# A change to a kernel

A Trainium2 kernel in Tile for eight cores. Each change is traced through the code before it is run; then its result is given, and at the end why.

## The inputs

From the reference program:

~~~python
kernel_name = 'mk_decoder_postln_d1_seqx_r8_4e7def'
~~~

The reference program's inputs, by name, type and shape, before any split over the cores:

~~~text
x: bfloat16 [128, 64, 128]
ctx_1024: bfloat16 [128, 64, 128]
L0_attn_Wq: bfloat16 [128, 128]
L0_attn_bq: bfloat16 [128]
L0_attn_Wk: bfloat16 [128, 128]
L0_attn_bk: bfloat16 [128]
L0_attn_Wv: bfloat16 [128, 128]
L0_attn_bv: bfloat16 [128]
L0_attn_Wg: bfloat16 [128, 128]
L0_attn_bg: bfloat16 [128]
L0_attn_Wo: bfloat16 [128, 128]
L0_attn_bo: bfloat16 [128]
L0_attn_gamma: bfloat16 [128]
L0_attn_beta: bfloat16 [128]
L0_xattn_wq_w: bfloat16 [128, 128]
L0_xattn_wq_b: bfloat16 [128]
L0_xattn_wk_w: bfloat16 [128, 128]
L0_xattn_wk_b: bfloat16 [128]
L0_xattn_wv_w: bfloat16 [128, 128]
L0_xattn_wv_b: bfloat16 [128]
L0_xattn_wo_w: bfloat16 [128, 128]
L0_xattn_wo_b: bfloat16 [128]
L0_ffn_w_qkv: bfloat16 [128, 384]
L0_ffn_w_o: bfloat16 [128, 128]
L0_ffn_g1: bfloat16 [128]
L0_ffn_b1: bfloat16 [128]
L0_ffn_wg: bfloat16 [128, 8]
L0_ffn_w1: bfloat16 [8, 128, 512]
L0_ffn_bb1: bfloat16 [8, 512]
L0_ffn_w2: bfloat16 [8, 512, 128]
L0_ffn_bb2: bfloat16 [8, 128]
L0_ffn_g2: bfloat16 [128]
L0_ffn_b2: bfloat16 [128]
~~~

## The kernel

This version passes the check below.

~~~python
import math
import ml_dtypes
import numpy as np
from concourse import mybir
BF = mybir.dt.bfloat16
F32 = mybir.dt.float32
ACTF = mybir.ActivationFunctionType
ALU = mybir.AluOpType
AX = mybir.AxisListType
NT = 1024
RS8 = 1.0 / math.sqrt(8.0)
NS = 4
W = NT // NS
NB = 16 // NS
NTI = 8 // NS
NG = 4 // NS
OFFS = [0, 5, 10, 15]
LNEXP = "natural_log_exp_and_others"
GELU = "gelu_apprx_tanh_and_others"
def input_shard_spec():
    ax = ("core_a", "core_b", "hbm")
    return {"x": (ax, None, None), "ctx_1024": (ax, None, None)}
def tables():
    p = np.arange(128)
    q = np.arange(64)
    ident = np.eye(128)
    cen = np.eye(128) - 1.0 / 128
    ones = np.full((128, 128), 1.0 / 128)
    one1 = np.ones((128, 64))
    cmask = (q[None, :] >= (p % 64)[:, None]).astype(np.float64)
    cb = np.concatenate([ident, cen, ones, one1, cmask], axis=1).astype(ml_dtypes.bfloat16)
    maskj = ((p[:, None] % 32) // 8 == np.arange(4)[None, :]).astype(np.float64)
    d = q[None, :] - (p % 64)[:, None]
    ret = np.where(d >= 0, np.power(0.99, np.maximum(d, 0)) * RS8, 0.0)
    eps = np.full((128, 1), 1e-5)
    cf = np.concatenate([maskj, ret, eps], axis=1).astype(np.float32)
    return cb, cf
def kernel(tc, ins, outs):
    nc = tc.nc
    cb_np, cf_np = tables()
    cb_d = nc.inline_tensor(cb_np, name="cb_tab")
    cf_d = nc.inline_tensor(cf_np, name="cf_tab")
    V, S, T, G, SP = nc.vector, nc.scalar, nc.tensor, nc.gpsimd, nc.sync
    with (
        tc.sbuf_pool(name="const", bufs=1) as cp,
        tc.sbuf_pool(name="act", bufs=1) as ap_,
        tc.sbuf_pool(name="work", bufs=2) as wp,
    ):
        def after(inst, earlier):
            for e in earlier:
                tc.add_manual_dep(inst, e.name, mybir.DependencyInfo(mybir.DependencyClass.NoSync, mybir.DependencyReason.DATA), reason="order")
        acts = []
        def table(name):
            i = S.preload_act_table_set(name)
            after(getattr(i, "ins", i), acts)
            acts.clear()
            return getattr(i, "ins", i)
        def actq(**kw):
            i = S.activation(**kw)
            acts.append(getattr(i, "ins", i))
            return acts[-1]
        S.preload_act_table_set("sigmoid_and_others")
        xin = ap_.tile([128, 8, 128], BF, name="xin")
        cin = ap_.tile([128, 8, 128], BF, name="cin")
        cb = cp.tile([128, cb_np.shape[1]], BF, name="cb")
        cf = cp.tile([128, cf_np.shape[1]], F32, name="cf")
        xv = ins["x"].rearrange("b s d -> (b s) d").rearrange("(t p) d -> p t d", p=128)
        cv = ins["ctx_1024"].rearrange("b s d -> (b s) d").rearrange("(t p) d -> p t d", p=128)
        def wload(eng, key, shape=None, src=None, name=None):
            a = ins[key]
            t = cp.tile(shape or list(a.shape), BF, name=name or key)
            eng.dma_start(out=t[:], in_=src if src is not None else a[:, :])
            return t
        vec1 = ["L0_attn_bv", "L0_attn_bg", "L0_attn_bk", "L0_attn_bq", "L0_attn_gamma", "L0_attn_beta", "L0_attn_bo"]
        vec2 = ["L0_xattn_wq_b", "L0_xattn_wk_b", "L0_xattn_wv_b", "L0_xattn_wo_b", "L0_ffn_g1", "L0_ffn_b1"]
        rows1 = cp.tile([32, 128], BF, name="rows1")
        rows2 = cp.tile([32, 128], BF, name="rows2")
        SP.dma_start(out=xin[:, 0:4, :], in_=xv[:, 0:4, :])
        S.dma_start(out=cb[:], in_=cb_d[:, :])
        SP.dma_start(out=xin[:, 4:8, :], in_=xv[:, 4:8, :])
        wk = wload(S, "L0_attn_Wk")
        wq = wload(SP, "L0_attn_Wq")
        S.dma_start(out=cf[:], in_=cf_d[:, :])
        wv = wload(SP, "L0_attn_Wv")
        wg = wload(S, "L0_attn_Wg")
        for i, v in enumerate(vec1):
            G.dma_start(out=rows1[i:i + 1, :], in_=ins[v].rearrange("(o d) -> o d", o=1))
        x_wk = wload(SP, "L0_xattn_wk_w")
        x_wv = wload(SP, "L0_xattn_wv_w")
        SP.dma_start(out=cin[:], in_=cv)
        wo = wload(SP, "L0_attn_Wo")
        x_wq = wload(SP, "L0_xattn_wq_w")
        x_wo = wload(SP, "L0_xattn_wo_w")
        for i, v in enumerate(vec2):
            G.dma_start(out=rows2[i:i + 1, :], in_=ins[v].rearrange("(o d) -> o d", o=1))
        f_qkv = wload(SP, "L0_ffn_w_qkv")
        f_wo = wload(SP, "L0_ffn_w_o")
        f_wg = wload(SP, "L0_ffn_wg")
        f_bb2 = wload(SP, "L0_ffn_bb2")
        f_bb1 = wload(SP, "L0_ffn_bb1")
        w1 = wload(SP, "L0_ffn_w1", [128, 8, 512], ins["L0_ffn_w1"].rearrange("e d f -> d e f"))
        w2 = wload(SP, "L0_ffn_w2", [128, 8, 4, 128], ins["L0_ffn_w2"].rearrange("e (p c) d -> p e c d", c=4))
        g2b = cp.tile([128, 128], BF, name="g2b")
        b2b = cp.tile([128, 128], BF, name="b2b")
        for t, k in ((g2b, "L0_ffn_g2"), (b2b, "L0_ffn_b2")):
            SP.dma_start(out=t[:], in_=ins[k][:].partition_broadcast(128))
        ID = cb[:, 0:128]
        CEN = cb[:, 128:256]
        ONE = cb[:, 256:384]
        ONE1 = cb[0:1, 384:448]
        MSK = cb[:, 448:512]
        MJ = [cf[:, j:j + 1] for j in range(4)]
        RET = cf[:, 4:68]
        EPS = cf[:, 68:69]
        vx1 = ap_.tile([128, 16, 8, 32], BF, name="vx1")
        vx2 = ap_.tile([128, 16, 8, 18], BF, name="vx2")
        vx3 = ap_.tile([128, 16, 8, 18], BF, name="vx3")
        V.memset(vx1[:], 0.0)
        for v in (vx2, vx3):
            V.memset(v[:], 0.0)
            for h2 in range(2):
                G.memset(v[64 * h2:64 * h2 + 64, :, :, 9 * h2 + 8:9 * h2 + 9], 1.0)
        mhalf = cp.tile([128, 8], F32, name="mhalf")
        V.memset(mhalf[:], -0.5)
        psum = tc.psum_pool(name="psA", bufs=3)
        pp = psum.__enter__()
        def mi(n=512, dt=F32):
            return pp.tile([128, n], dt, name="mi", tag="mi", bufs=3)
        def zct():
            return pp.tile([128, W], F32, name="zc", tag="zc", bufs=2)
        def sc():
            return pp.tile([128, 512], F32, name="sc", tag="sc", bufs=3)
        def big(name):
            return ap_.tile([128, NT], BF, name=name)
        xT, cT, qT, kT, k2T, oT, x1T, x2T, gT, nT, hT = [
            big(n) for n in ("xT", "cT", "qT", "kT", "k2T", "oT", "x1T", "x2T", "gT", "nT", "hT")]
        qm = ap_.tile([128, 4, NT], BF, name="qm")
        pT = ap_.tile([128, 8, NT], BF, name="pT")
        osb = ap_.tile([128, 8, 128], BF, name="osb")
        rall = ap_.tile([128, 8, 32], F32, name="rall")
        cols1 = cp.tile([128, 32], F32, name="cols1")
        cols2 = cp.tile([128, 32], F32, name="cols2")
        colsb = cp.tile([128, 2, 32], BF, name="colsb")
        bb1c = cp.tile([128, 4, 8], F32, name="bb1c")
        cbias = cp.tile([128, 2], F32, name="cbias")
        woc = cp.tile([128, 128], BF, name="woc")
        fwoc = cp.tile([128, 128], BF, name="fwoc")
        xw = {n: cp.tile([128, 128], BF, name="xw" + n) for n in "qkvo"}
        def col(v):
            if v in vec1:
                i = vec1.index(v)
                return cols1[:, i:i + 1]
            i = vec2.index(v)
            return cols2[:, i:i + 1]
        def colb(v):
            if v in vec1:
                i = vec1.index(v)
                return colsb[:, 0, i:i + 1]
            i = vec2.index(v)
            return colsb[:, 1, i:i + 1]
        def hs(st):
            return slice(st * W, st * W + W)
        def h5(hf):
            return slice(hf * 512, hf * 512 + 512)
        def transpose_in(src, dst, st, ev):
            pt = mi(1024, BF)
            for t in range(NTI):
                T.transpose(pt[:, t * 128:(t + 1) * 128], src[:, st * NTI + t, :], ID)
            ev(dst[:, hs(st)], pt[:, 0:W])
        def vcopy(o, i):
            V.tensor_copy(out=o, in_=i)
        def scopy(o, i):
            S.activation(out=o, in_=i, func=ACTF.Copy)
        def proj(lhsT, rhsT, st):
            pt = mi()
            T.matmul(pt[:, 0:W], lhsT=lhsT, rhs=rhsT[:, hs(st)], start=True, stop=True)
            return pt[:, 0:W]
        def vadd(dst, pt, st, bias):
            if bias is None:
                V.tensor_copy(out=dst[:, hs(st)], in_=pt)
            else:
                V.tensor_scalar(out=dst[:, hs(st)], in0=pt, scalar1=bias, scalar2=None, op0=ALU.add)
        def qmask(st):
            for j in range(4):
                V.tensor_scalar(out=qm[:, j, hs(st)], in0=qT[:, hs(st)], scalar1=MJ[j], scalar2=None, op0=ALU.mult)
        def vproj(srcT, wvt, st, brow=None):
            pt = mi()
            pv = pt[:, 0:W].rearrange("p (b x) -> p b x", b=NB)
            wr = wvt.rearrange("p (a h e) -> p a h e", h=2, e=8)
            if brow is not None:
                br = brow.rearrange("p (a h e) -> p a h e", h=2, e=8)
                for h2 in range(2):
                    T.matmul(pv[64 * h2:64 * h2 + 64].rearrange("p b (a e) -> p b a e", e=8), lhsT=ONE1,
                             rhs=br[:, :, h2, :].unsqueeze(1).to_broadcast([1, NB, 8, 8]),
                             start=True, stop=False, tile_position=(0, 64 * h2))
            for h2 in range(2):
                for bi in range(NB):
                    b = st * NB + bi
                    T.matmul(pv[64 * h2:64 * h2 + 64, bi, :], lhsT=srcT[:, b * 64:b * 64 + 64],
                             rhs=wr[:, :, h2, :], start=brow is None, stop=brow is None or bi == NB - 1, tile_position=(0, 64 * h2))
            return pt[:, 0:W]
        def vevac(pt, vx, st, w, engs):
            pv = pt.rearrange("p (b a e) -> p b a e", b=NB, a=8)
            for h2 in range(2):
                r = slice(64 * h2, 64 * h2 + 64)
                engs[h2](vx[r, st * NB:st * NB + NB, :, h2 * w:h2 * w + 8], pv[r])
        def scores(kT_, g4, g):
            pt = sc()
            r = slice(32 * g, 32 * g + 32)
            pv = pt[:].rearrange("p (jj b q) -> p jj b q", jj=2, b=4)
            for bi in range(4):
                b = g4 * 4 + bi
                cs = slice(b * 64, b * 64 + 64)
                for h2 in range(2):
                    T.matmul(pv[64 * h2:64 * h2 + 64, :, bi, :], lhsT=kT_[r, cs], rhs=qm[r, h2::2, cs],
                             start=True, stop=True, tile_position=(32 * g, 64 * h2))
            return pt
        def pdst(g4, g):
            return pT[:, 2 * g:2 * g + 2, g4 * 256:(g4 + 1) * 256]
        def ln_tail(zc, bias, dst, st):
            sq = wp.tile([128, W], BF, name=f"sq{st}")
            if bias is None:
                S.activation(out=sq[:], in_=zc[:], func=ACTF.Square)
            else:
                S.activation(out=sq[:], in_=zc[:], func=ACTF.Square, bias=bias)
            yield
            pv = mi()
            T.matmul(pv[:, 0:W], lhsT=ONE, rhs=sq[:], start=True, stop=True)
            lnv = wp.tile([128, W], F32, name=f"lnv{st}")
            S.activation(out=lnv[:], in_=pv[:, 0:W], func=ACTF.Ln, bias=EPS)
            yield
            rs = wp.tile([128, W], F32, name=f"rs{st}")
            S.activation(out=rs[:], in_=lnv[:], func=ACTF.Exp, scale=-0.5)
            yield
            if bias is None:
                V.tensor_tensor(out=dst[:, hs(st)], in0=zc[:], in1=rs[:], op=ALU.mult)
            else:
                V.scalar_tensor_tensor(out=dst[:, hs(st)], in0=zc[:], scalar=bias, in1=rs[:], op0=ALU.add, op1=ALU.mult)
            yield
        def prep1():
            pr = mi(1024, BF)
            T.transpose(pr[:, 0:len(vec1)], rows1[0:len(vec1), :], ID[0:len(vec1), 0:len(vec1)])
            V.tensor_copy(out=cols1[:, 0:len(vec1)], in_=pr[:, 0:len(vec1)])
            V.tensor_copy(out=colsb[:, 0, 0:len(vec1)], in_=pr[:, 0:len(vec1)])
        def prep_k():
            for nm, src in (("k", x_wk), ("v", x_wv)):
                pt = mi()
                T.matmul(pt[:, 0:128], lhsT=src[:], rhs=ID, start=True, stop=True)
                S.activation(out=xw[nm][:], in_=pt[:, 0:128], func=ACTF.Copy)
            pr = mi(1024, BF)
            T.transpose(pr[:, 0:len(vec2)], rows2[0:len(vec2), :], ID[0:len(vec2), 0:len(vec2)])
            V.tensor_copy(out=cols2[:, 0:len(vec2)], in_=pr[:, 0:len(vec2)])
            V.tensor_copy(out=colsb[:, 1, 0:len(vec2)], in_=pr[:, 0:len(vec2)])
        def center(src, dst):
            sm = cp.tile([128, 1], F32, name="sm", tag="sm", bufs=2)
            V.tensor_reduce(out=sm[:], in_=src[:], axis=AX.X, op=ALU.add)
            V.tensor_scalar(out=sm[:], in0=sm[:], scalar1=1.0 / 128, scalar2=None, op0=ALU.mult)
            V.tensor_scalar(out=dst[:], in0=src[:], scalar1=sm[:], scalar2=None, op0=ALU.subtract)
        def prep_o():
            center(wo, woc)
            pt = mi()
            T.matmul(pt[:, 0:1], lhsT=CEN, rhs=colb("L0_attn_bo"), start=True, stop=True)
            V.tensor_copy(out=cbias[:, 0:1], in_=pt[:, 0:1])
        def prep_q():
            pt = mi()
            T.matmul(pt[:, 0:128], lhsT=x_wq[:], rhs=ID, start=True, stop=True)
            S.activation(out=xw["q"][:], in_=pt[:, 0:128], func=ACTF.Copy)
            pt = mi()
            T.matmul(pt[:, 0:128], lhsT=x_wo[:], rhs=CEN, start=True, stop=True)
            S.activation(out=xw["o"][:], in_=pt[:, 0:128], func=ACTF.Copy)
            pt = mi()
            T.matmul(pt[:, 0:1], lhsT=CEN, rhs=colb("L0_xattn_wo_b"), start=True, stop=False)
            T.matmul(pt[:, 0:1], lhsT=xw["o"][:], rhs=colb("L0_xattn_wv_b"), start=False, stop=True)
            V.tensor_copy(out=cbias[:, 1:2], in_=pt[:, 0:1])
        def prep_f():
            center(f_wo, fwoc)
            pr = mi(1024, BF)
            for c in range(4):
                T.transpose(pr[:, c * 8:c * 8 + 8], f_bb1[0:8, c::4], ID[0:8, 0:8])
            V.tensor_copy(out=bb1c[:], in_=pr[:, 0:32].rearrange("p (c e) -> p c e", c=4))
        def stage_gate(st):
            pt = proj(wg[:], xT, st)
            actq(out=gT[:, hs(st)], in_=pt, func=ACTF.Sigmoid, bias=col("L0_attn_bg"))
        def ctx_kv(st):
            transpose_in(cin, cT, st, vcopy)
            pt = proj(xw["k"][:], cT, st)
            vadd(k2T, pt, st, col("L0_xattn_wk_b"))
            yield
            vevac(vproj(cT, xw["v"][:], st), vx2, st, 9, (scopy, vcopy))
            yield
        def softmax_pv(vx, st, rbase):
            for tp in range(NTI // 2):
                po = mi()
                pov = po[:, 0:288].rearrange("p (t a w) -> p t a w", t=2, a=8)
                for ti in range(2):
                    t = st * NTI + tp * 2 + ti
                    for bb in range(2):
                        b = 2 * t + bb
                        for pr_ in range(8):
                            T.matmul(pov[64 * bb:64 * bb + 64, ti, pr_, :], lhsT=pT[:, pr_, b * 64:b * 64 + 64],
                                     rhs=vx[:, b, pr_, :], start=True, stop=True, tile_position=(0, 64 * bb))
                pw = po[:, 0:288].rearrange("p (x w) -> p x w", w=9)
                t0 = st * NTI + tp * 2
                r = rall[:, rbase + t0 // 2, :]
                V.reciprocal(out=r, in_=pw[:, :, 8])
                V.tensor_tensor(out=osb[:, t0:t0 + 2, :].rearrange("p t (h e) -> p (t h) e", e=8),
                                in0=pw[:, :, 0:8], in1=r.unsqueeze(2).to_broadcast([128, 32, 8]), op=ALU.mult)
                yield
            pt = mi(1024, BF)
            for ti in range(NTI):
                T.transpose(pt[:, ti * 128:(ti + 1) * 128], osb[:, st * NTI + ti, :], ID)
            V.tensor_copy(out=oT[:, hs(st)], in_=pt[:, 0:W])
            yield
        def attn_softmax(kT_, vx, st, rbase, causal):
            for g4 in range(st * NG, st * NG + NG):
                for g in range(4):
                    pt = scores(kT_, g4, g)
                    S.activation(out=pdst(g4, g), in_=pt[:].rearrange("p (x n) -> p x n", x=2), func=ACTF.Exp, scale=RS8)
                    if causal:
                        o = pdst(g4, g).rearrange("p x (b q) -> p x b q", q=64)
                        V.tensor_tensor(out=o, in0=o, in1=MSK.unsqueeze(1).unsqueeze(1).to_broadcast([128, 2, 4, 64]), op=ALU.mult)
                    yield
            yield from softmax_pv(vx, st, rbase)
        def stream(st):
            vadd(kT, proj(wk[:], xT, st), st, col("L0_attn_bk"))
            vadd(qT, proj(wq[:], xT, st), st, col("L0_attn_bq"))
            yield
            qmask(st)
            vevac(vproj(xT, wv[:], st, rows1[0:1, :]), vx1, st, 8, (scopy, scopy))
            yield
            for g4 in range(st * NG, st * NG + NG):
                for g in range(4):
                    pt = scores(kT, g4, g)
                    o = pdst(g4, g).rearrange("p x (b q) -> p x b q", q=64)
                    mk = RET.unsqueeze(1).unsqueeze(1).to_broadcast([128, 2, 4, 64])
                    if g == 1:
                        tmp = wp.tile([128, 512], BF, name=f"sraw{st}")
                        S.activation(out=tmp[:], in_=pt[:], func=ACTF.Copy)
                        G.tensor_tensor(out=o, in0=tmp[:].rearrange("p (x b q) -> p x b q", x=2, b=4), in1=mk, op=ALU.mult)
                    else:
                        V.tensor_tensor(out=o, in0=pt[:].rearrange("p (x b q) -> p x b q", x=2, b=4), in1=mk, op=ALU.mult)
                    yield
            po = mi()
            vf = vx1[:].rearrange("p b (a r) w -> p b a (r w)", r=2)
            for bi in range(NB):
                b = st * NB + bi
                for par in range(2):
                    for a in range(4):
                        T.matmul(po[32 * a:32 * a + 32, bi * 64:bi * 64 + 64], lhsT=vf[:, b, a, 16 * par:16 * par + 32],
                                 rhs=pT[:, 2 * a + par, b * 64:b * 64 + 64], start=(par == 0), stop=(par == 1),
                                 tile_position=(0, 32 * a))
            S.activation(out=oT[:, hs(st)], in_=po[:, 0:W], func=ACTF.Copy)
            yield
            zc = zct()
            T.matmul(zc[:], lhsT=CEN, rhs=oT[:, hs(st)], start=True, stop=True)
            yield from ln_tail(zc, None, nT, st)
            V.tensor_scalar(out=nT[:, hs(st)], in0=nT[:, hs(st)], scalar1=col("L0_attn_gamma"), scalar2=col("L0_attn_beta"),
                            op0=ALU.mult, op1=ALU.add)
            V.tensor_tensor(out=nT[:, hs(st)], in0=nT[:, hs(st)], in1=gT[:, hs(st)], op=ALU.mult)
            zc = zct()
            T.matmul(zc[:], lhsT=CEN, rhs=xT[:, hs(st)], start=True, stop=False)
            T.matmul(zc[:], lhsT=woc[:], rhs=nT[:, hs(st)], start=False, stop=True)
            yield
            yield from ln_tail(zc, cbias[:, 0:1], x1T, st)
            vadd(qT, proj(xw["q"][:], x1T, st), st, col("L0_xattn_wq_b"))
            qmask(st)
            yield
            yield from attn_softmax(k2T, vx2, st, 0, False)
            zc = zct()
            T.matmul(zc[:], lhsT=CEN, rhs=x1T[:, hs(st)], start=True, stop=False)
            T.matmul(zc[:], lhsT=xw["o"][:], rhs=oT[:, hs(st)], start=False, stop=True)
            yield
            yield from ln_tail(zc, cbias[:, 1:2], x2T, st)
            vadd(kT, proj(f_qkv[:, 128:256], x2T, st), st, None)
            vadd(qT, proj(f_qkv[:, 0:128], x2T, st), st, None)
            yield
            qmask(st)
            vevac(vproj(x2T, f_qkv[:, 256:384], st), vx3, st, 9, (scopy, vcopy))
            yield
            yield from attn_softmax(kT, vx3, st, 4, True)
            zc = zct()
            T.matmul(zc[:], lhsT=CEN, rhs=x2T[:, hs(st)], start=True, stop=False)
            T.matmul(zc[:], lhsT=fwoc[:], rhs=oT[:, hs(st)], start=False, stop=True)
            yield
            yield from ln_tail(zc, None, nT, st)
            V.tensor_scalar(out=hT[:, hs(st)], in0=nT[:, hs(st)], scalar1=col("L0_ffn_g1"), scalar2=col("L0_ffn_b1"),
                            op0=ALU.mult, op1=ALU.add)
            yield
        wr_ = ap_.tile([128, 8, 8], F32, name="wr")
        wT = ap_.tile([8, 8, 128], BF, name="wT")
        def tcols(st, t):
            return slice(st * 512 + t, st * 512 + 512, 4)
        def router(st):
            pl = mi()
            plv = pl[:, 0:32].rearrange("p (t e) -> p t e", e=8)
            for t in range(4):
                T.matmul(plv[:, t, :], lhsT=hT[:, tcols(st, t)], rhs=f_wg[:], start=True, stop=True)
            lg = wp.tile([128, 4, 8], F32, name="lg")
            ex = wp.tile([128, 4, 8], F32, name="ex")
            mk = wp.tile([128, 4, 8], F32, name="mk")
            s8 = wp.tile([128, 4, 8], F32, name="s8")
            wrb = wp.tile([128, 4, 8], BF, name="wrb")
            sm = wp.tile([128, 4], F32, name="smr")
            bc = [128, 4, 8]
            V.tensor_copy(out=lg[:], in_=plv)
            for t in range(4):
                V.max(out=s8[:, t, :], in_=lg[:, t, :])
            V.tensor_tensor(out=mk[:], in0=lg[:], in1=s8[:, :, 1:2].to_broadcast(bc), op=ALU.is_ge)
            V.tensor_tensor(out=lg[:], in0=lg[:], in1=s8[:, :, 0:1].to_broadcast(bc), op=ALU.subtract)
            actq(out=ex[:], in_=lg[:], func=ACTF.Exp)
            yield
            V.tensor_tensor(out=ex[:], in0=ex[:], in1=mk[:], op=ALU.mult)
            V.tensor_reduce(out=sm[:], in_=ex[:], axis=AX.X, op=ALU.add)
            V.reciprocal(out=sm[:], in_=sm[:])
            w = wr_[:, st * 4:st * 4 + 4, :]
            V.tensor_tensor(out=w, in0=ex[:], in1=sm[:].unsqueeze(2).to_broadcast(bc), op=ALU.mult)
            V.tensor_copy(out=wrb[:], in_=w)
            pw8 = mi(1024, BF)
            for t in range(4):
                T.transpose(pw8[0:8, t * 128:(t + 1) * 128], wrb[:, t, :], ID)
            V.tensor_copy(out=wT[:, st * 4:st * 4 + 4, :], in_=pw8[0:8, 0:512].rearrange("p (t n) -> p t n", t=4))
            yield
        prep1()
        for st in range(NS):
            transpose_in(xin, xT, st, vcopy if st % 2 == 0 else scopy)
        for st in range(NS):
            stage_gate(st)
        table(LNEXP)
        def side():
            for _ in range(2 if NS == 4 else 6):
                yield
            prep_k()
            yield
            prep_o()
            yield
            yield from ctx_kv(0)
            prep_q()
            yield
            for st in range(1, NS):
                yield from ctx_kv(st)
            prep_f()
            yield
        done = set()
        def run(st):
            yield from stream(st)
            done.add(st)
            hf = st // (NS // 2)
            if all(i in done for i in range(hf * (NS // 2), (hf + 1) * (NS // 2))):
                yield from router(hf)
        gens = [(run(st), OFFS[st]) for st in range(NS)] + [(side(), 0)]
        step = 0
        live = list(gens)
        while live:
            for item in list(live):
                if step >= item[1] and next(item[0], "end") == "end":
                    live.remove(item)
            step += 1
        psum.__exit__(None, None, None)
        acc = ap_.tile([128, 8, 128], F32, name="acc")
        xb = ap_.tile([128, 8, 128], BF, name="xb")
        fin = ap_.tile([128, 8, 128], BF, name="fin")
        u = ap_.tile([128, 8, 128], F32, name="u")
        every = [ap_.tile([128, 8, 512], BF, name=f"every{i}") for i in range(2)]
        ov = outs[0].rearrange("b s d -> (b s) d").rearrange("(r h p t) d -> h p r (t d)", r=8, h=2, p=128)
        with (
            tc.psum_pool(name="psM", bufs=2, reuse_waits="tile") as pm,
            tc.psum_pool(name="psY", bufs=3, reuse_waits="tile") as py_,
            tc.psum_pool(name="psX", bufs=1, reuse_waits="tile") as px,
        ):
            tg = table(GELU)
            def base(st):
                pb = px.tile([128, 512], F32, name="pb", tag="px")
                for ti in range(4):
                    o = pb[:, ti * 128:(ti + 1) * 128]
                    T.matmul(o, lhsT=hT[:, tcols(st, ti)], rhs=ID, start=True, stop=False)
                    T.matmul(o, lhsT=wT[:, st * 4 + ti, :], rhs=f_bb2[:], start=False, stop=True)
                V.tensor_copy(out=acc[:, st * 4:st * 4 + 4, :], in_=pb[:].rearrange("p (t d) -> p t d", t=4))
            def xbase(st):
                pt = px.tile([128, 1024], BF, name="ptx", tag="px")
                for t in range(4):
                    T.transpose(pt[:, t * 128:(t + 1) * 128], x2T[:, tcols(st, t)], ID)
                V.tensor_tensor(out=xb[:, st * 4:st * 4 + 4, :], in0=pt[:, 0:512].rearrange("p (t d) -> p t d", t=4),
                                in1=b2b[:].unsqueeze(1).to_broadcast([128, 4, 128]), op=ALU.add)
            def mm1(e, c, st, h1):
                pt = pm.tile([128, 1024], F32, name="pm", tag="pm")
                halves = (0, 1) if st is None else (st,)
                for hf in halves:
                    T.matmul(pt[:, h5(hf)], lhsT=w1[:, e, c::4], rhs=hT[:, h5(hf)], start=True, stop=True)
                sl = slice(0, 1024) if st is None else h5(st)
                actq(out=h1[:, c, sl], in_=pt[:, sl], func=ACTF.Gelu_apprx_tanh, bias=bb1c[:, c, e:e + 1])
                if e == 0:
                    after(acts[-1], [tg])
            def mm2(e, t8, h1, pyt, k):
                st, t = t8 // 4, t8 % 4
                o = pyt[:, k * 128:(k + 1) * 128]
                for c in range(4):
                    T.matmul(o, lhsT=h1[:, c, tcols(st, t)], rhs=w2[:, e, c, :], start=(c == 0), stop=(c == 3))
            def comb(e, t8, pyt, k):
                V.scalar_tensor_tensor(out=acc[:, t8, :], in0=pyt[:, k * 128:(k + 1) * 128], scalar=wr_[:, t8, e:e + 1],
                                       in1=acc[:, t8, :], op0=ALU.mult, op1=ALU.add)
            def pytile():
                return py_.tile([128, 512], F32, name="py", tag="py")
            st6 = ap_.tile([128, 8, 6], F32, name="st6")
            mv = ap_.tile([128, 2, 8, 2], F32, name="mv")
            rs = ap_.tile([128, 2, 8], F32, name="rs2")
            def stats(src, i, tl):
                for t in tl:
                    V.bn_stats(out=st6[:, t, :], in_=src[:, t, :])
                for t in tl:
                    V.bn_aggr(out=mv[:, i, t, :], in_=st6[:, t, :])
            def rstd(i, tl, act):
                sl = slice(tl[0], tl[-1] + 1)
                if act:
                    after(actq(out=rs[:, i, sl], in_=mv[:, i, sl, 1], func=ACTF.Ln, bias=EPS), [tl_])
                    S.activation(out=rs[:, i, sl], in_=rs[:, i, sl], func=ACTF.Exp, scale=-0.5)
                else:
                    G.tensor_scalar(out=rs[:, i, sl], in0=mv[:, i, sl, 1], scalar1=1e-5, scalar2=None, op0=ALU.add)
                    G.tensor_tensor(out=rs[:, i, sl], in0=rs[:, i, sl], in1=mhalf[:, sl], op=ALU.pow)
            def final(tl, act):
                stats(acc, 0, tl)
                rstd(0, tl, act)
                for t in tl:
                    V.scalar_tensor_tensor(out=u[:, t, :], in0=acc[:, t, :], scalar=mv[:, 0, t, 0:1], in1=g2b[:],
                                           op0=ALU.subtract, op1=ALU.mult)
                yield
                for t in tl:
                    V.scalar_tensor_tensor(out=u[:, t, :], in0=u[:, t, :], scalar=rs[:, 0, t:t + 1], in1=xb[:, t, :],
                                           op0=ALU.mult, op1=ALU.add)
                stats(u, 1, tl)
                rstd(1, tl, act)
                yield
                for t in tl:
                    V.tensor_scalar(out=fin[:, t, :], in0=u[:, t, :], scalar1=mv[:, 1, t, 0:1], scalar2=rs[:, 1, t:t + 1],
                                    op0=ALU.subtract, op1=ALU.mult)
                yield
            def send(st):
                with tc.collective(replica_groups=[list(range(8))], shared_outs=[every[st][:]], sems=1) as cc:
                    (recv,) = cc.sems
                    cc.remote_dma_broadcast_einops(every[st][:], fin[:, st * 4:st * 4 + 4, :].rearrange("p t d -> p (t d)"),
                                                   remote_sem=recv, repeat="R p f -> S p R f")
                    cc.wait_inc(recv, 16, acquire=[every[st][:]])
                for i in range(2):
                    (SP, S)[i].dma_start(out=ov[st, :, i * 4:i * 4 + 4], in_=every[st][:, i * 4:i * 4 + 4, :])
            units = [(e, None) for e in range(6)] + [(6, 0), (7, 0), (6, 1), (7, 1)]
            prev = None
            def second(prev, c):
                if prev is None:
                    return
                e, st, h1 = prev
                if st is None:
                    if c % 2 == 0:
                        prev_py[0] = pytile()
                    for k in range(2):
                        t8 = c * 2 + k
                        kk = (c % 2) * 2 + k
                        mm2(e, t8, h1, prev_py[0], kk)
                        comb(e, t8, prev_py[0], kk)
                else:
                    if c == 0:
                        prev_py[0] = pytile()
                    mm2(e, st * 4 + c, h1, prev_py[0], c)
                    comb(e, st * 4 + c, prev_py[0], c)
            prev_py = [None]
            h1s = {}
            pend = None
            base(0)
            base(1)
            fA = None
            for ui, (e, st) in enumerate(units):
                h1 = wp.tile([128, 4, 1024], BF, name="h1", tag="h1", bufs=3)
                for c in range(4):
                    mm1(e, c, st, h1)
                    second(prev, c)
                    if fA is not None:
                        if next(fA, "done") == "done":
                            fA = None
                            send(0)
                prev = (e, st, h1)
                if ui == 1:
                    xbase(0)
                    xbase(1)
                if ui == 8:
                    fA = final([0, 1, 2, 3], False)
            tl_ = table(LNEXP)
            for c in range(4):
                second(prev, c)
                if fA is not None and next(fA, "done") == "done":
                    fA = None
                    send(0)
            for _ in final([4, 5, 6, 7], True):
                pass
            send(1)
~~~

## The check

Each version is built for the chip and then run in the instruction-level simulator with its race detector on. The run must end, and the outputs must be finite and agree with the reference within bounds. A version can fail by a data race, a semaphore race, a deadlock, NaN or inf, wrong values, a read of memory that it has not written, or a refusal by the build. The simulator fills memory that was never written with NaN and refuses most reads of bytes that still belong to an earlier tile. Tile gives a tile its slot at its first write; tiles of one tag take their slots in the order in which the code first writes them, while other ready work may be reordered; a deadlock over slots is found when the kernel is built.

## Change 1, to the kernel above

~~~diff
--- before.py
+++ after.py
@@ -9,6 +9,8 @@
 AX = mybir.AxisListType
 NT = 1024
 RS8 = 1.0 / math.sqrt(8.0)
+ET_ = mybir.EngineType
+MANUAL = {ET_.PE, ET_.Activation, ET_.DVE}
 NS = 4
 W = NT // NS
 NB = 16 // NS
@@ -450,11 +452,12 @@
         gens = [(run(st), OFFS[st]) for st in range(NS)] + [(side(), 0)]
         step = 0
         live = list(gens)
-        while live:
-            for item in list(live):
-                if step >= item[1] and next(item[0], "end") == "end":
-                    live.remove(item)
-            step += 1
+        with tc.manual_schedule(engines=MANUAL):
+            while live:
+                for item in list(live):
+                    if step >= item[1] and next(item[0], "end") == "end":
+                        live.remove(item)
+                step += 1
         psum.__exit__(None, None, None)
         acc = ap_.tile([128, 8, 128], F32, name="acc")
         xb = ap_.tile([128, 8, 128], BF, name="xb")
~~~

### Trace

1. Hunk 1 adds `ET_ = mybir.EngineType` and `MANUAL = {ET_.PE, ET_.Activation, ET_.DVE}`; it touches no buffer. Hunk 2 puts the loop that drives `gens` inside `with tc.manual_schedule(engines=MANUAL):`. Loop body, shapes, tags and pools stay the same. The affected work is everything from `stream`, `router` and `side` on TensorE, ScalarE and VectorE, with PSUM tags `mi` (3 slots), `sc` (3) and `zc` (2).

2. Names: `mybir` is imported above the new lines, and `ET_` is defined before `MANUAL`. Neither name clashes with `tl_` or `wr_`. The body of `manual_schedule` is not printed; its name and its engine set say that these three engines keep the order in which the code issues. GpSimd and SyncE are outside the set. The rest follows from that reading.

3. PSUM space: `mi` [128,512] F32 is 2 KiB, or [128,1024] BF also 2 KiB, so 3 banks. `sc` takes 3 banks. `zc` is [128,256] F32, 1 KiB padded to a bank, so 2 banks. The sum is 8 of 8 and is unchanged.

4. Question: with a fixed order on three engines, can a tile be held while its owner's remaining work stands behind a request for the same tag? In this kernel a tile must be held across a `yield` for this to matter. `sc`: `scores` and the reader of `pt` sit in one segment before the `yield`. `mi`: in `ln_tail` `pv` is written and read by the `Ln` before its `yield`; in `softmax_pv` `po` is consumed by the reciprocal and the multiply before the `yield`; in `router` `plv` is copied out before it. In `prep_q` three `mi` tiles are taken, each evacuated at once. These two tags cannot be held by an owner that needs a later place in the queue.

5. `zc` is different. `zc = zct()` is written by a matmul, and its last reader is the VectorE multiply in the last segment of `ln_tail`, several yields later. The segments of one stream must be numbered (NS=4, NG=1, NTI=2).
   - 0: k and q projections. 1: `qmask`, `vevac`. 2 to 5: the four `g` of retention. 6: `po`, `oT`.
   - 7: first `zc` matmul and `Square` (no `yield` between them). 8: `pv` matmul, `Ln`. 9: `Exp`. 10: multiply reads `zc`.
   - 11: second `zc`, two matmuls. 12: `Square`. 13: `pv` matmul, `Ln`. 14: `Exp`. 15: multiply.
   - 16: `qT`, `qmask`. 17 to 20: four `g` of cross attention. 21: `po`. 22: transposes to `oT`.
   - 23: third `zc`. 24: `Square`. 25: `Ln`. 26: `Exp`. 27: multiply.
   - 28, 29, then 30 to 33, 34, 35 for self attention. 36: fourth `zc`, held to 40.

6. `OFFS = [0, 5, 10, 15]` and `if step >= item[1]` place segment n of stream s at step n + 5s. The `zc` holds in steps are:
   - stream 0: 7-10, 11-15, 23-27, 36-40
   - stream 1: 12-15, 16-20, 28-32, 41-45
   - stream 2: 17-20, 21-25, 33-37, 46-50
   - stream 3: 22-25, 26-30, 38-42, 51-55

7. First trips: at step 12 stream 1 takes a slot while stream 0 holds one, so two are in use. At step 16 stream 1 takes its second tile; both tiles taken earlier had their last reader issued in step 15. At step 17 stream 2 takes the other slot. At step 21 both holds of 16-20 and 17-20 have their last readers issued, so stream 2 takes one slot, and stream 3 takes the other at step 22. Two slots suffice so far.

8. Step 23: `for item in list(live)` visits stream 0 first. Its segment 23 issues `T.matmul(zc[:], lhsT=CEN, rhs=x1T[:, hs(st)], start=True, stop=False)` into a third `zc`. The two slots belong to stream 2 (segment 11 at step 21) and stream 3 (segment 7 at step 22). Their last readers, segment 15 and segment 10, both stand at step 25.

9. Can either slot be freed while TensorE stands at that matmul? Stream 2's multiply reads `rs`, made by `Exp` from `lnv`, made by `Ln` from `pv`, written by `T.matmul(pv[:, 0:W], lhsT=ONE, rhs=sq[:], ...)`. That matmul is segment 13, step 23, visited after stream 0, so it stands behind the waiting matmul on TensorE. Stream 3's chain needs its segment 8, also step 23 and also visited after stream 0. Both holders need a TensorE instruction queued behind the one that waits for them. This closes a cycle: the `zc` matmul waits for a release, the release waits for a multiply, the multiply waits for a `pv` matmul, and that one waits in order behind the `zc` matmul.

10. Could TensorE overtake? The Trainium skill, on the tensor engine, says its queue reorders only by pulling LDWEIGHTS ahead, while MATMULs start and complete in program order. So hardware does not break the cycle. In the version before, the scheduler could place the two `pv` matmuls ahead of the third `zc`, which accounts for two slots having sufficed there.

11. Remaining places. Producers against consumers in code order: `side` runs `prep_k` at step 2, `prep_o` at 3, `ctx_kv(0)` at 4 and 5, `prep_q` at 6; stream 0 reads `woc` at 11, `xw["q"]` at 16 and `k2T` at 17, all later. No consumer is issued ahead of its writer. The GpSimd multiply of `g == 1` reads `tmp`, written by the ScalarE copy just before it, and its `pT` output is first read at segment 6; no cycle there. A second crowding of `zc` appears at step 38 (streams 2 done at 37, 0 to 40, 3 from 38), which is two only.

12. Weighing: the cycle at step 23 follows from fixed counts (two slots, three holds over steps 23 to 25), not from timing, so it meets every schedule that keeps TensorE in code order. It is found when slots are allocated at build, before any value is computed. The only doubt is the unprinted meaning of `manual_schedule`. The forecast is a deadlock over the `zc` slots.

Verdict before the run: it deadlocks (chance of passing: 6 in 100).

### Result

The version deadlocked.

~~~text
concourse.bass_interp.DeadlockException: Deadlock detected!
Tile zc_922 (needed by I-923, InstMatmult from kernel.py::372) is waiting for a slot of tag 'zc' (without tag= or offset=, a tile's tag is its name) of pool 'psA' (bufs=2); all of that tag's slots are held by zc_865, zc_918.
If the tiles on a line above must be live at the same time, raise bufs= for their tag or give some of them another tag.
Core 0, ins I-924, InstMatmult from kernel.py::373 deadlocked waiting for instruction I-923, InstMatmult from kernel.py::372 to start in instruction I-924
Core 0, ins I-926, InstMatmult from kernel.py::217 deadlocked waiting for instruction I-924, InstMatmult from kernel.py::373 to start in instruction I-926
Core 0, ins I-927, InstMatmult from kernel.py::217 deadlocked waiting for instruction I-926, InstMatmult from kernel.py::217 to start in instruction I-927
Core 0, ins I-928, InstMatmult from kernel.py::217 deadlocked waiting for instruction I-926, InstMatmult from kernel.py::217 to start in instruction I-928
Core 0, ins I-930, InstMatmult from kernel.py::217 deadlocked waiting for instruction I-927, InstMatmult from kernels/tile_own_5
~~~

## Trying a fix

Steps 8 and 9 of the trace found this: zc_922 is stream 0's third `zc`, zc_865 and zc_918 the tiles of streams 2 and 3, and bufs=2 is one slot short. A repair can supply a third slot; `sc`, unheld across a `yield`, can give its bank.

~~~diff
--- before.py
+++ after.py
@@ -130,7 +130,7 @@
             return pp.tile([128, n], dt, name="mi", tag="mi", bufs=3)
         def zct():
-            return pp.tile([128, W], F32, name="zc", tag="zc", bufs=2)
+            return pp.tile([128, W], F32, name="zc", tag="zc", bufs=3)
         def sc():
-            return pp.tile([128, 512], F32, name="sc", tag="sc", bufs=3)
+            return pp.tile([128, 512], F32, name="sc", tag="sc", bufs=2)
         def big(name):
             return ap_.tile([128, NT], BF, name=name)
~~~

The listed holds overlap at most three deep, in steps 23 to 25; everywhere else two suffice, so each `zc` request finds a slot whose release stands earlier in code order. PSUM stays at 3 + 2 + 3 = 8 banks. The new risk is `sc` with two slots, but its reader stands in the same segment as its matmuls, before the next request. The remaining doubt is an ordering fault that the build had not reached; it weighs little. Chance of passing: 92 in 100.

The patched version passed the check.

The run confirms that three `zc` slots and two `sc` slots pass under the fixed order; it was not run on a chip. The patch cures the fault: a third slot meets the peak of three holds, and the manual order stays whole. It gives up the third `sc` slot, so at most two score tiles overlap their readers. The two edits were run together, so neither is proven alone.

## Why change 1 failed

The rule that decides is in the message: a new tile of a tag waits while all slots of that tag are held. In a fixed order the slots must cover every hold whose release needs an instruction queued behind the waiter. Before the change nothing fixed that order: ready `pv` matmuls could be placed ahead of the third `zc`, so two slots sufficed.

On a chip. The build stops while the instructions are being ordered, so no program exists and nothing reaches a chip.

The trace in hindsight. The forecast was right. Steps 6 to 9 decided it, and they hold. Step 2 rested on a guess, since the body of `manual_schedule` is not printed; the message bears it out for TensorE, because I-926, a matmul from another line, waits for I-924 to start. In step 11 the crowding at step 38 recounts to two holds. The failing version did not reach it; the patched version passed with the whole loop in place.

To carry over. When engines are fixed to code order, lay out on the step grid the holds of every pool tile that stays live across a yield. Where holds exceed `bufs`, check whether the release needs an instruction queued behind the waiter on its engine, or behind an instruction that depends on the waiter on another engine whose order is fixed.
